# A change to a kernel

A Trainium2 kernel in raw Bass. Each change is traced through the code before it is run; then its result is given, and at the end why.

## The inputs

From the reference program:

~~~python
kernel_name = 'mk_conv_preact_d2_conv_nchw256_r4_c53013'
~~~

The reference program's inputs, by name, type and shape:

~~~text
x: float32 [4, 64, 24, 24]
L0_conv_w_off: float32 [18, 64, 3, 3]
L0_conv_b_off: float32 [18]
L0_conv_w_def: float32 [64, 64, 3, 3]
L0_conv_b_def: float32 [64]
L1_conv_w_off: float32 [27, 64, 3, 3]
L1_conv_b_off: float32 [27]
L1_conv_w: float32 [64, 64, 3, 3]
L1_conv_b: float32 [64]
L1_conv_gamma: float32 [64]
L1_conv_beta: float32 [64]
~~~

## The kernel

This version passes the check below. Parts that the changes do not touch are left out, as marked.

~~~python
from contextlib import ExitStack
import numpy as np
import concourse.bass as bass
from concourse import mybir
F32, F16, I32 = mybir.dt.float32, mybir.dt.float16, mybir.dt.int32
ALU = mybir.AluOpType
ACT = mybir.ActivationFunctionType
AX = mybir.AxisListType
B, C, H, W = 4, 64, 24, 24
HW = H * W
TAPS = 9
LAYERS = 2
PAIRS = B // 2
STAGES = LAYERS * PAIRS
HALF = HW // 2
PADW = W + 2
BANK = 512
GN_EPS = 1e-5
ROWS = 5
REACH = 2
SPAN = ROWS * W
BLOCKS = -(-H // ROWS)
BIG = 32.0
OFF = 27
NOFF = 2 * TAPS
OFF_LANES = 68
PX, BY, ONE, LO, PY = 27, 28, 31, 32, 59
MLO = 64
MASK_LANES = MLO + OFF
YLO = 64
YROWS = 2 * YLO
THIRD = 8
UNITS = STAGES * 3
UPX = THIRD * W
WINDOWS = THIRD + 2
SLOT = TAPS * W
CHUNKS = 4
AHEAD = 2
Y_AHEAD = 3
X_AHEAD = 4
XA_BUFS = 5
RING = 4
def first(t):
    return min(max(t - REACH, 0), H - ROWS)
def taps_of(w):
    rows = [ky for ky in range(3) if 0 <= w - ky < THIRD]
    return 3 * rows[0], 3 * rows[-1] + 3
CHUNK_WINDOWS = [(0, 8, 1, 9), (2, 3), (4, 5), (6, 7)]
CHUNK_AT = {0: 0, 1: 1, 2: 2, 3: 3}
W_AT = {5: (0, 1), 6: (2, 3), 7: (4, 5), 8: (6, 7, 8)}
def head():
    return [("stats", 0), ("aggr", 0), ("norm", 0), ("normed", 0), ("xt", (0, 0)), ("xt", (0, 1)), ("conv", (0, 0, 5)),
            ("stats", 1), ("aggr", 1), ("norm", 1), ("normed", 1), ("conv", (0, 5, 9)), ("offsets", 0),
            ("split", (0, 0, 4)), ("conv", (1, 0, 5)), ("y", (0, 0))]
def plan():
    at = {g: [] for g in range(-TAPS - X_AHEAD, UNITS * TAPS)}
    def put(g, name, arg):
        at[g].append((name, arg))
    def rows(m, j, g):
        put(g, "y", (m, j))
        rows_out(m, j, g + 1)
    def rows_out(m, j, g):
        if m >= PAIRS:
            put(g, "mask", (m, j))
        put(g, "y high", (m, j))
        put(g, "y low", (m, j))
    rows_out(0, 0, -13)
    put(-13, "conv", (1, 5, 9))
    put(-11, "largest", 0)
    put(-10, "flag", 0)
    put(-9, "xt", (1, 0))
    put(-8, "xt", (1, 1))
    put(-7, "offsets", 1)
    put(-4, "split", (1, 0, 1))
    put(-3, "split", (1, 1, 2))
    put(-2, "split", (1, 2, 3))
    put(-1, "split", (1, 3, 4))
    put(0, "largest", 1)
    put(1, "flag", 1)
    for j in range(3):
        for m in range(STAGES):
            if m or j:
                rows(m, j, 27 * (m - 1) + 13 + 9 * j)
    for m in range(PAIRS, STAGES):
        g = 27 * (m - 1)
        put(g, "aggr", m)
        put(g + 1, "norm", m)
        put(g + 2, "normed", m)
        put(g + 3, "xt", (m, 0))
        put(g + 4, "xt", (m, 1))
        for i, t0, t1 in ((3, 0, 1), (4, 1, 4), (5, 4, 5), (6, 5, 6), (7, 6, 7), (8, 7, 8), (9, 8, 9)):
            put(g + i, "conv", (m, t0, t1))
        put(g + 9, "offsets", m)
        put(g + 10, "split", (m, 0, 2))
        put(g + 11, "split", (m, 2, 4))
        put(g + 11, "sigmoid", m)
        put(g + 12, "mask split", (m, 0, 2))
        put(g + 13, "mask split", (m, 2, 4))
        put(g + 15, "largest", m)
        put(g + 16, "flag", m)
    g = 27 * (STAGES - 1)
    put(g, "final mean", 0)
    put(g + 1, "final var", 0)
    put(g + 2, "final out", 0)
    return at
PLAN = plan()
def sampled(g, ahead):
    n = g + TAPS + ahead
    return n if 0 <= n < UNITS * TAPS else None
def per_step(*samples):
    yield from head()
    for g, parts in PLAN.items():
        for name, ahead in samples:
            if (n := sampled(g, ahead)) is not None:
                yield name, n
        yield from parts
        if g % 27 == 26 and g > 0:
            yield "stage end", g // 27
def numbered(program, names):
    jobs, by = {}, []
    for name, arg in program:
        if name == "stage end":
            by.append(len(jobs))
        elif name in names:
            jobs[name, arg] = len(jobs)
    return jobs, by
BY_ACT, BY_DVE = ("x", "xt", "y"), ("s", "norm", "flag", "mask")
FILL, _ = numbered(per_step(("x", X_AHEAD), ("s", Y_AHEAD)), BY_ACT + BY_DVE)
ACT_TAKE, ACT_TAKES_BY = numbered(per_step(("x", X_AHEAD)), BY_ACT)
DVE_TAKE, DVE_TAKES_BY = numbered(per_step(("s", AHEAD)), BY_DVE)
IN_BANK = {r: job for job, r in FILL.items()}
JOB = {("conv", m): m for m in range(STAGES)}
JOB |= {(f"final {name}", p): STAGES + 2 * p + i for p in range(PAIRS) for i, name in enumerate(("mean", "var"))}
def constants():
    q_row, q_col = np.arange(SPAN) // W, np.arange(SPAN) % W
    ex = np.zeros((128, TAPS, 128), np.float16)
    ef = np.zeros((128, TAPS, 128), np.float16)
    em = np.zeros((128, TAPS, 128), np.float16)
    sel = np.zeros((128, TAPS, 128), np.float16)
    ey = np.zeros((128, 2, YLO), np.float16)
    my = np.zeros((128, 2, YLO), np.float16)
    for k in range(TAPS):
        rows = slice(ROWS * k, ROWS * (k + 1))
        ex[[2 * k + 1, LO + 2 * k + 1, PX], k, 0:SPAN] = 1
        ex[ONE, k, 0:SPAN] = k % 3 - 1 - q_col
        ef[[2 * k, LO + 2 * k, PY], k, 0:SPAN] = 1
        ef[ONE, k, 0:SPAN] = k // 3 - 1 - q_row
        em[[NOFF + k, MLO + NOFF + k], k, 0:SPAN] = 1
        ey[[2 * k, LO + 2 * k, BY + k // 3], :, rows] = 1
        ey[ONE, :, rows] = -np.arange(ROWS)
        my[[NOFF + k, MLO + NOFF + k], :, rows] = 1
        for part in range(2):
            for i in range(ROWS):
                sel[part * YLO + k * ROWS + i, k, 0:SPAN] = q_row == i
    soon = np.concatenate([a.reshape(128, -1) for a in (ey, my, ex, sel)], 1)
    late = np.concatenate([a.reshape(128, -1) for a in (ef, em)], 1)
    at = np.arange(128)
    same = at[:, None] // 2 == at[None, :] // 2
    ident = np.eye(128, dtype=np.float32)
    pair = np.where(same, 0.5, 0).astype(np.float32)
    diff = np.where(same, -0.5, 0).astype(np.float32) + ident
    block = np.where(at[:, None] // C == at[None, :] // C, 1 / C, 0).astype(np.float32)
    full = np.concatenate([ident, pair, diff, block], 1)
    low = (at >= YLO).astype(np.float32)
    cols = np.concatenate([low[:, None], np.tile(-ROWS * np.arange(BLOCKS, dtype=np.float32), (128, 1))], 1)
    p = np.arange(HW)
    r = p // W
    pos = np.stack([p % W] + [r + ky - 1 - np.clip(r + ky - 1 - REACH, 0, H - ROWS) for ky in range(3)] + [np.ones(HW), r])
    return soon, late, full, cols, np.repeat(pos.astype(np.float16)[:, None], 2, 1)
def build(nc, x, w_off, w_def, vecs, c_soon, c_late, c_full, c_pos, out):
    ctx = ExitStack()
    with ctx:
        def sb(name, shape, dt=F32):
            return ctx.enter_context(nc.sbuf_tensor(name, shape, dt))
        def sem(name):
            return ctx.enter_context(nc.semaphore(name))
        x_l = sb("x_l", [128, PAIRS, HW])
        x_mid = sb("x_mid", [128, PAIRS, HW])
        xn = [sb(f"xn{i}", [128, HW]) for i in range(2)]
        xpad = [sb(f"xpad{i}", [128, PADW * PADW]) for i in range(2)]
        xpad_v = [v[:, :].rearrange("p (h w) -> p h w", h=PADW) for v in xpad]
        w_o = [sb(f"w_o{l}", [128, TAPS, 64]) for l in range(LAYERS)]
        w_d = [sb(f"w_d{l}", [128, TAPS, 128]) for l in range(LAYERS)]
        vec = sb("vec", [128, 12])
        soon = sb("soon", [128, 2 * YROWS + 2 * TAPS * 128], F16)
        late = sb("late", [128, 2 * TAPS * 128], F16)
        full = sb("full", [128, 4 * 128])
        b_off = [vec[:, l:l + 1] for l in range(LAYERS)]
        b_def = [vec[:, 2 + l:3 + l] for l in range(LAYERS)]
        gamma, beta = vec[:, 4:5], vec[:, 5:6]
        low_y = vec[0:YROWS, 6:7]
        ident, pair_m, diff_m, block_m = (full[:, 128 * i:128 * (i + 1)] for i in range(4))
        def tables(v):
            return v.rearrange("p (k q) -> p k q", k=TAPS)
        ey, my = soon[:, 0:YROWS], soon[:, YROWS:2 * YROWS]
        ex = tables(soon[:, 2 * YROWS:2 * YROWS + TAPS * 128])
        sel = tables(soon[:, 2 * YROWS + TAPS * 128:])
        ef, em = tables(late[:, 0:TAPS * 128]), tables(late[:, TAPS * 128:])
        bn = sb("bn", [128, STAGES + PAIRS, 3, 6])
        chan = sb("chan", [128, STAGES, 2])
        group = sb("group", [128, STAGES, 3])
        gsq = sb("gsq", [128, STAGES])
        gvar = sb("gvar", [128, STAGES])
# ... lines 204 to 212 left out
        flag = sb("flag", [1, STAGES], I32)
        pos = [sb(f"pos{i}", [OFF_LANES, 2, HW], F16) for i in range(2)]
# ... lines 215 to 217 left out
        ya = sb("ya", [YROWS, 2 * UPX])
        yu = sb("yu", [YROWS, 2 * UPX])
        ym = sb("ym", [YROWS, 2 * UPX])
        yh = sb("yh", [YROWS, 2 * UPX], F16)
        ytent = [sb(f"ytent{i}", [YROWS, 2, UPX], F16) for i in range(2)]
        xa = sb("xa", [SPAN, XA_BUFS, 2 * UPX])
        s = [sb(f"s{i}", [SPAN, WINDOWS + THIRD, SLOT]) for i in range(2)]
        val = [sb(f"val{i}", [128, WINDOWS, SLOT]) for i in range(2)]
        zeros = sb("zeros", [1, HALF], F16)
        y = sb("y", [128, PAIRS, HW])
        fin = sb("fin", [128, PAIRS, 8])
        res = sb("res", [128, PAIRS, HW])
        g_ex, g_ef, g_em = (sb(n, [128, 128], F16) for n in ("g_ex", "g_ef", "g_em"))
# ... lines 231 to 233 left out
        ring = ctx.enter_context(nc.psum_tensor("ring", [128, RING, BANK], F32))
        ib, xb = ring[:, 0:2, :], ring[:, 2:4, :]
        vb = ctx.enter_context(nc.psum_tensor("vb", [128, 2, BANK], F32))
        ob = ctx.enter_context(nc.psum_tensor("ob", [128, 2, BANK], F32))
# ... lines 238 to 249 left out
        off_ready, omax_ready, flag_ready = sem("off_ready"), sem("omax_ready"), sem("flag_ready")
        pos_high, pos_low = sem("pos_high"), sem("pos_low")
        sig_ready, mask_high, mask_low = sem("sig_ready"), sem("mask_high"), sem("mask_low")
        yu_ready, yh_ready, ytent_ready = sem("yu_ready"), sem("yh_ready"), sem("ytent_ready")
        ring_full, act_took, dve_took = sem("ring_full"), sem("act_took"), sem("dve_took")
        xu_ready = sem("xu_ready")
        vb_full, val_ready = sem("vb_full"), sem("val_ready")
        sums_full, sums_taken = sem("sums_full"), sem("sums_taken")
        fin_stats, fin_var, fin_rstd, fin_ready = sem("fin_stats"), sem("fin_var"), sem("fin_rstd"), sem("fin_ready")
        relu_ready, res_ready, stored = sem("relu_ready"), sem("res_ready"), sem("stored")
        g_act, g_dve, g_pe, g_sum, g_out = ([sem(f"{n}{m}") for m in range(STAGES)]
                                            for n in ("g_act", "g_dve", "g_pe", "g_sum", "g_out"))
        block = ctx.enter_context(nc.Block())
        def where(m):
            return m // PAIRS, m % PAIRS
        def wait_full(eng, name, arg):
            if (name, arg) in FILL:
                eng.wait_ge(ring_full, FILL[name, arg] + 1)
            else:
                eng.wait_ge(t_full, JOB[name, arg] + 1)
        def wait_taken(eng, name, arg):
            if name in BY_ACT:
                eng.wait_ge(act_took, ACT_TAKE[name, arg] + 1)
            elif name in BY_DVE:
                eng.wait_ge(dve_took, DVE_TAKE[name, arg] + 1)
            else:
                eng.wait_ge(t_free, JOB[name, arg] + 1)
        def bank(name, arg):
            return ring[:, FILL[name, arg] % RING, :]
        def pos_wait(eng, m):
            eng.wait_ge(pos_high, 4 * (m + 1))
            eng.wait_ge(pos_low, 4 * (m + 1))
        def quarters(tile, m):
            for h in range(2):
                for i in range(2):
                    r = 64 * h + 32 * i
                    yield tile[r:r + OFF, :], i, slice(HALF * h, HALF * (h + 1))
        def shifted_wait(eng, m):
            eng.wait_ge(shifted_here[m % 2], 16 * 8 * (m // 2 + 1))
        def halves(v):
            return v.rearrange("p (h c) -> p h c", h=2)
        def g_steps(l):
            return 2 * (1 + BLOCKS + 1), 2 * (1 + l + 2 * BLOCKS), 2 * (1 + l + 2 * BLOCKS) + 1
        def conv_bank(m):
            return sums if m == 1 else tb
        def far(eng, m):
            eng.wait_ge(flag_ready, m + 1)
            return eng.value_load(flag[0:1, m:m + 1], min_val=0, max_val=1) != 0
        @block.sync
        def _(sp):
            def pair_of(a, p):
                return a[2 * p:2 * p + 2].rearrange("i c f -> (i c) f")
            sp.dma_start(x_l[:, 0, :], pair_of(x, 0)).then_inc(x_here[0], 16)
            sp.dma_start(w_o[0][:, :, :], w_off[0]).then_inc(wo_here[0], 16)
            sp.dma_start(x_l[:, 1, :], pair_of(x, 1)).then_inc(x_here[1], 16)
            sp.dma_start(soon[:, :], c_soon).then_inc(soon_here, 16)
            sp.wait_ge(cleared, 3)
            for i in range(2):
                sp.dma_start(pos[i][PX:ONE + 1, :, :], c_pos[0:5]).then_inc(pos_const, 16)
                sp.dma_start(pos[i][PY:PY + 1, :, :], c_pos[5:6]).then_inc(pos_const, 16)
            sp.wait_ge(cleared, 7)
            for l in range(LAYERS):
                for i in range(2):
                    sp.dma_start(w_d[l][64 * i:64 * i + 64, :, 64 * i:64 * i + 64], w_def[l]).then_inc(wd_here[l], 16)
                if l == 0:
                    sp.dma_start(w_o[1][:, :, :], w_off[1]).then_inc(wo_here[1], 16)
            sp.dma_start(late[:, :], c_late).then_inc(late_here, 16)
            def shifts(m):
                wait_taken(sp, "xt", (m, 1))
                for r in range(1, ROWS):
                    n = SPAN - W * r
                    a, b = blk[m % 2], shifted[m % 2]
                    sp.dma_start(b[0:n, :, r - 1, :], a[W * r:SPAN, 0:BLOCKS - 1, :]).then_inc(shifted_here[m % 2], 16)
                    sp.dma_start(b[n:SPAN, :, r - 1, :], a[0:W * r, 1:BLOCKS, :]).then_inc(shifted_here[m % 2], 16)
            for m in range(STAGES):
                shifts(m)
            for p in range(PAIRS):
                sp.wait_ge(res_ready, p + 1)
                sp.dma_start(pair_of(out, p), res[:, p, :]).then_inc(stored, 16)
            sp.wait_ge(stored, 16 * PAIRS)
        @block.gpsimd
        def _(pool):
            nc.gpsimd.memset(minus_half[:, :], -0.5).then_inc(cleared, 1)
            for i in range(2):
                nc.gpsimd.memset(pos[i][:, :, :].bitcast(F32), 0.0).then_inc(cleared, 1)
            for i in range(2):
                nc.gpsimd.memset(xpad[i][:, :], 0.0).then_inc(cleared, 1)
            for l in range(LAYERS):
                nc.gpsimd.memset(w_d[l][:, :, :], 0.0).then_inc(cleared, 1)
            for i in range(2):
                nc.gpsimd.memset(msk[i][:, :, :].bitcast(F32), 0.0).then_inc(cleared, 1)
            nc.gpsimd.memset(zeros[:, :], 0.0).then_inc(cleared, 1)
            def norm(m):
                pool.wait_ge(gvar_ready, m + 1)
                nc.gpsimd.tensor_tensor(rstd[:, m:m + 1], gvar[:, m:m + 1], minus_half[:, :], ALU.pow)\
                    .then_inc(rstd_ready, 1)
            def final_var(p):
                pool.wait_ge(fin_var, p + 1)
                nc.gpsimd.tensor_tensor(fin[:, p, 5:6], fin[:, p, 4:5], minus_half[:, :], ALU.pow).then_inc(fin_rstd, 1)
            def clamp(g):
                if (n := sampled(g, X_AHEAD)) is not None:
                    wait_taken(pool, "x", n)
                    v = xa[:, n % XA_BUFS, :]
                    nc.gpsimd.tensor_scalar(v, v, 1.0, 0.0, ALU.min, ALU.max).then_inc(xu_ready, 1)
            part = {"norm": norm, "final var": final_var}
            pool.wait_ge(cleared, 1)
            for name, a in head():
                if name in part:
                    part[name](a)
            for g, parts in PLAN.items():
                clamp(g)
# ... lines 361 to 365 left out
        def _(act):
            act.dma_start(full[:, :], c_full).then_inc(full_here, 16)
            act.dma_start(vec[:, :], vecs).then_inc(vec_here, 16)
            act.wait_ge(cleared, 1)
            nc.scalar.activation(warm[:, :], minus_half[:, :], ACT.Sigmoid).then_inc(warmed, 1)
            act.wait_ge(vec_here, 16)
            def transposed(a):
                m, i = a
                wait_full(act, "xt", a)
                v = bank("xt", a)
                if i:
                    nc.scalar.activation(blk[m % 2][0:HW - 4 * SPAN, 4, :], v[0:HW - 4 * SPAN, 0:128], ACT.Copy)\
                        .then_inc(act_took, 1)
                else:
                    nc.scalar.activation(blk[m % 2][:, 0:4, :], v[0:SPAN, :].rearrange("q (j c) -> q j c", j=4),
                                         ACT.Copy).then_inc(act_took, 1)
            def normed(m):
                act.wait_ge(xn_ready, m + 1)
                if m < 2:
                    act.wait_ge(cleared, 4 + m)
                else:
                    wait_full(act, "conv", m - 2)
                nc.scalar.activation(xpad_v[m % 2][:, 1:H + 1, 1:W + 1], xn[m % 2][:, :].rearrange("p (h w) -> p h w", h=H),
                                     ACT.Copy).then_inc(xpad_ready, 1)
            def offsets(m):
                l, p = where(m)
                wait_full(act, "conv", m)
                if m:
                    act.wait_ge(pos_low, 4 * m)
                    act.wait_ge(omax_ready, m)
                if m > PAIRS:
                    act.wait_ge(mask_low, 4 * (m - PAIRS))
                nc.scalar.activation(off[:, :], conv_bank(m)[:, 0:HALF], ACT.Identity, bias=b_off[l]).then_inc(t_free, 1)
            def split(a):
                m, q0, q1 = a
                act.wait_ge(cleared, 3)
                act.wait_ge(off_ready, 2 * m + 1)
                for v, i, c in list(quarters(off_h, m))[q0:q1]:
                    nc.scalar.activation(pos[m % 2][0:OFF, i, c], v, ACT.Copy).then_inc(pos_high, 1)
            def sigmoid(m):
                n = m - PAIRS
                wait_taken(act, "conv", m)
                if n:
                    act.wait_ge(mask_low, 4 * n)
                    act.wait_ge(mask_high, 4 * n)
                nc.scalar.activation(sig[:, :], off[:, :], ACT.Sigmoid).then_inc(sig_ready, 1)
                act.wait_ge(sig_ready, 2 * n + 1)
                nc.scalar.activation(sig_h[:, :], sig[:, :], ACT.Copy).then_inc(sig_ready, 1)
            def mask_split(a):
                m, q0, q1 = a
                act.wait_ge(cleared, 9)
                act.wait_ge(sig_ready, 2 * (m - PAIRS) + 2)
                for v, i, c in list(quarters(sig_h, m))[q0:q1]:
                    nc.scalar.activation(msk[m % 2][0:OFF, i, c], v, ACT.Copy).then_inc(mask_high, 1)
            def rows(a):
                m, j = a
                n = 3 * m + j
                wait_full(act, "y", a)
                if n:
                    act.wait_ge(yu_ready, n)
                nc.scalar.activation(ya[:, :], bank("y", a)[0:YROWS, 0:2 * UPX], ACT.Abs).then_inc(act_took, 1)
            def y_high(a):
                m, j = a
                n = 3 * m + j
                if n:
                    act.wait_ge(ytent_ready, n)
                if m < PAIRS:
                    act.wait_ge(yu_ready, n + 1)
                else:
                    wait_taken(act, "mask", a)
                nc.scalar.activation(yh[:, :], (yu if m < PAIRS else ym)[:, :], ACT.Identity, scale=low_y).then_inc(yh_ready, 1)
            def column_distances(g):
                if (n := sampled(g, X_AHEAD)) is not None:
                    wait_full(act, "x", n)
                    if n >= XA_BUFS:
                        wait_taken(act, "s", n - XA_BUFS)
                    nc.scalar.activation(xa[:, n % XA_BUFS, :], bank("x", n)[0:SPAN, 0:2 * UPX], ACT.Abs)\
                        .then_inc(act_took, 1)
            def values(g):
                u, k = divmod(g, TAPS)
                if g < 0 or k not in CHUNK_AT:
                    return
                c = CHUNK_AT[k]
                n = CHUNKS * u + c
                act.wait_ge(vb_full, n + 1)
                if u >= 2:
                    act.wait_ge(sums_full, u - 1)
                v = vb[:, n % 2, 0:2 * SLOT].rearrange("p (w c) -> p w c", w=2)
                d = val[u % 2]
                if c:
                    nc.scalar.activation(d[:, 2 * c:2 * c + 2, :], v, ACT.Copy).then_inc(val_ready, 1)
                else:
                    nc.scalar.activation(d[:, 0:2, 0:6 * W], v[:, :, 0:6 * W], ACT.Copy).then_inc(val_ready, 1)
                    nc.scalar.activation(d[:, THIRD:THIRD + 2, 3 * W:SLOT], v[:, :, 3 * W:SLOT], ACT.Copy)\
                        .then_inc(val_ready, 1)
            def sums_out(u):
                m, j = divmod(u, 3)
                l, p = where(m)
                if l:
                    act.wait_ge(sums_full, u + 1)
                    nc.scalar.activation(y[:, p, UPX * j:UPX * (j + 1)], sums[:, 0:UPX], ACT.Identity, bias=b_def[l])\
                        .then_inc(sums_taken, 1)
            def general(m):
# ... lines 469 to 471 left out
                with act.Fori(0, TAPS) as k:
# ... lines 473 to 477 left out
                    for i in range(2):
                        na1, np1 = na // 2, (np_ - 1) // 2
                        act.wait_ge(g_pe[m], np_ * k + np1 * i + 2)
                        nc.scalar.activation(halves(g_xt[:, :]), xb[0:SPAN, :, 0:HALF], ACT.Abs).then_inc(g_act[m], 1)
                        for j in range(BLOCKS):
                            act.wait_ge(g_pe[m], np_ * k + np1 * i + 3 + l + 2 * j)
                            if i or j:
                                act.wait_ge(g_dve[m], nd * k + (nd // 2) * i + 1 + l + 2 * j)
                            nc.scalar.activation(halves(g_yt[:, :]), ib[0:SPAN, :, 0:HALF], ACT.Abs,
                                                 bias=vec[0:SPAN, 7 + j:8 + j]).then_inc(g_act[m], 1)
                        act.wait_ge(g_pe[m], np_ * k + np1 * i + 2 + l + 2 * BLOCKS)
                        r = slice(64 * i, 64 * i + 64)
# ... lines 490 to 493 left out
                        .then_inc(g_out[m], 1)
                act.wait_ge(g_out[m], 1)
            def final_out(p):
                act.wait_ge(fin_ready, p + 1)
                nc.scalar.activation(res[:, p, :], y[:, p, :], ACT.Relu, scale=fin[:, p, 6:7], bias=fin[:, p, 7:8])\
                    .then_inc(relu_ready, 1)
            part = {"normed": normed, "xt": transposed, "offsets": offsets, "split": split, "sigmoid": sigmoid, "mask split": mask_split, "y": rows, "y high": y_high, "final out": final_out}
            for name, a in head():
                if name in part:
                    part[name](a)
            for g, parts in PLAN.items():
                column_distances(g)
                values(g)
# ... lines 507 to 516 left out
        def _(dve):
            count = [0]
            def then(ins):
                count[0] += 1
                ins.then_inc(dve_c, 1)
                dve.wait_ge(dve_c, count[0])
            def stats(m):
                dve.wait_ge(x_here[m], 16)
                for i in range(3):
                    nc.vector.bn_stats(bn[:, m, i, :], x_l[:, m, UPX * i:UPX * (i + 1)]).then_inc(dve_c, 1)
                    count[0] += 1
            def aggr(m):
                dve.wait_ge(dve_c, count[0])
                nc.vector.bn_aggr(chan[:, m, :], bn[:, m, :, :]).then_inc(stats_ready, 1)
            def norm(m):
                wait_full(dve, "norm", m)
                nc.vector.tensor_copy(group[:, m, :], bank("norm", m)[:, 0:3]).then_inc(dve_took, 1)
                wait_taken(dve, "norm", m)
                then(nc.vector.tensor_tensor(gsq[:, m:m + 1], group[:, m, 2:3], group[:, m, 2:3], ALU.mult))
                nc.vector.tensor_scalar(gvar[:, m:m + 1], group[:, m, 1:2], gsq[:, m:m + 1], GN_EPS, ALU.add, ALU.add)\
                    .then_inc(gvar_ready, 1)
            def source(m):
                return (x_mid if m >= PAIRS else x_l)[:, m % PAIRS, :]
            def normed(m):
                dve.wait_ge(rstd_ready, m + 1)
                if m >= 2:
                    dve.wait_ge(xpad_ready, m - 1)
                    wait_full(dve, "xt", (m - 2, 1))
                nc.vector.tensor_scalar(xn[m % 2][:, :], source(m), group[:, m, 0:1], rstd[:, m:m + 1], ALU.subtract, ALU.mult)\
                    .then_inc(xn_ready, 1)
            def split(a):
                m, q0, q1 = a
                if q0 == 0:
                    wait_taken(dve, "conv", m)
                    if m:
                        dve.wait_ge(pos_high, 4 * m)
                    nc.vector.tensor_scalar(off_h[:, :], off[:, :], -BIG, BIG, ALU.max, ALU.min).then_inc(off_ready, 1)
                    nc.vector.tensor_scalar(off_c[:, :], off[:, :], -BIG, BIG, ALU.max, ALU.min).then_inc(off_ready, 1)
                    dve.wait_ge(off_ready, 2 * m + 2)
                for (v, i, c), (high, _, _) in list(zip(quarters(off_c, m), quarters(off_h, m)))[q0:q1]:
                    nc.vector.tensor_tensor(pos[m % 2][LO:LO + OFF, i, c], v, high, ALU.subtract).then_inc(pos_low, 1)
            def mask_split(a):
                m, q0, q1 = a
                dve.wait_ge(cleared, 9)
                dve.wait_ge(sig_ready, 2 * (m - PAIRS) + 2)
                for (v, i, c), (high, _, _) in list(zip(quarters(sig, m), quarters(sig_h, m)))[q0:q1]:
                    nc.vector.tensor_tensor(msk[m % 2][MLO:MLO + OFF, i, c], v, high, ALU.subtract).then_inc(mask_low, 1)
            def largest(m):
                nc.vector.tensor_reduce(omax[:, m:m + 1], off[:, :], axis=AX.X, op=ALU.max, apply_absolute_value=True)\
                    .then_inc(omax_ready, 1)
            def find_far(m):
                wait_full(dve, "flag", m)
                v = bank("flag", m)[0:1, 0:128].rearrange("p (a k d) -> p a k d", a=4, k=16)[:, :, 0:TAPS, 0]
                nc.vector.tensor_reduce(oall[:, m:m + 1], v, axis=AX.XY, op=ALU.max).then_inc(dve_took, 1)
                wait_taken(dve, "flag", m)
                nc.vector.tensor_scalar(flag[:, m:m + 1], oall[:, m:m + 1], float(REACH), None, ALU.is_gt)\
                    .then_inc(flag_ready, 1)
            def rows(a):
                m, j = a
                n = 3 * m + j
                wait_taken(dve, "y", a)
                if n:
                    dve.wait_ge(ytent_ready, n)
                    dve.wait_ge(yh_ready, n)
                nc.vector.tensor_scalar(yu[:, :], ya[:, :], 1.0, 1.0, ALU.min, ALU.subtract).then_inc(yu_ready, 1)
            def masked(a):
                m, j = a
                wait_full(dve, "mask", a)
                dve.wait_ge(yu_ready, 3 * m + j + 1)
                nc.vector.tensor_tensor(ym[:, :], bank("mask", a)[0:YROWS, 0:2 * UPX], yu[:, :], ALU.mult)\
                    .then_inc(dve_took, 1)
            def y_low(a):
                m, j = a
                n = 3 * m + j
                dve.wait_ge(yh_ready, n + 1)
                if n >= 2:
                    wait_full(dve, "s", TAPS * (n - 1) - 1)
                d = ytent[n % 2][:, :, :].rearrange("p i c -> p (i c)")
                nc.vector.tensor_tensor(d, (yu if m < PAIRS else ym)[:, :], yh[:, :], ALU.subtract).then_inc(ytent_ready, 1)
            def sampling(g):
                if (n := sampled(g, AHEAD)) is not None:
                    u, k = divmod(n, TAPS)
                    if u >= 2 and k == 0:
                        dve.wait_ge(vb_full, CHUNKS * (u - 1))
                    dve.wait_ge(xu_ready, n + 1)
                    wait_full(dve, "s", n)
                    nc.vector.scalar_tensor_tensor(
                        out=s[u % 2][:, k // 3:k // 3 + 2 * THIRD, W * k:W * (k + 1)],
                        in0=xa[:, n % XA_BUFS, :].rearrange("q (r c) -> q r c", c=W), scalar=1.0,
                        in1=bank("s", n)[0:SPAN, 0:2 * UPX].rearrange("q (r c) -> q r c", c=W),
                        op0=ALU.subtract, op1=ALU.mult).then_inc(dve_took, 1)
            def residual(u):
                m, j = divmod(u, 3)
                l, p = where(m)
                if not l:
                    c = slice(UPX * j, UPX * (j + 1))
                    dve.wait_ge(vec_here, 16)
                    dve.wait_ge(sums_full, u + 1)
                    nc.vector.scalar_tensor_tensor(out=x_mid[:, p, c], in0=sums[:, 0:UPX], scalar=b_def[0],
                                                   in1=x_l[:, p, c], op0=ALU.add, op1=ALU.add).then_inc(sums_taken, 1)
            def summed_stats(u):
                m, j = divmod(u, 3)
                l, p = where(m)
                c = slice(UPX * j, UPX * (j + 1))
                dve.wait_ge(sums_taken, u + 1)
                v = (y if l else x_mid)[:, p, c]
                nc.vector.bn_stats(bn[:, PAIRS + m, j, :], v).then_inc(dve_c, 1)
                count[0] += 1
# ... lines 625 to 657 left out
            def final_mean(p):
                dve.wait_ge(dve_c, count[0])
                nc.vector.bn_aggr(fin[:, p, 0:2], bn[:, 2 * PAIRS + p, :, :]).then_inc(fin_stats, 1)
                wait_full(dve, "final mean", p)
                nc.vector.tensor_copy(fin[:, p, 2:4], tb[:, 0:2]).then_inc(t_free, 1)
                wait_taken(dve, "final mean", p)
                then(nc.vector.tensor_tensor(fin[:, p, 4:5], fin[:, p, 0:1], fin[:, p, 2:3], ALU.subtract))
                nc.vector.tensor_tensor(fin[:, p, 5:6], fin[:, p, 4:5], fin[:, p, 4:5], ALU.mult).then_inc(fin_stats, 1)
            def final_var(p):
                wait_full(dve, "final var", p)
                nc.vector.tensor_scalar(fin[:, p, 4:5], tb[:, 0:1], fin[:, p, 3:4], GN_EPS, ALU.add, ALU.add)\
                    .then_inc(t_free, 1)
                wait_taken(dve, "final var", p)
                dve.sem_inc(fin_var, 1)
                dve.wait_ge(fin_rstd, p + 1)
                then(nc.vector.tensor_scalar(fin[:, p, 6:7], fin[:, p, 5:6], gamma, None, ALU.mult))
                then(nc.vector.tensor_tensor(fin[:, p, 4:5], fin[:, p, 2:3], fin[:, p, 6:7], ALU.mult))
                nc.vector.tensor_scalar(fin[:, p, 7:8], fin[:, p, 4:5], -1.0, beta, ALU.mult, ALU.add).then_inc(fin_ready, 1)
            def final_out(p):
                dve.wait_ge(relu_ready, p + 1)
                nc.vector.tensor_tensor(res[:, p, :], res[:, p, :], x_mid[:, p, :], ALU.add).then_inc(res_ready, 1)
# ... lines 679 to 699 left out
        def _(pe):
            mm = nc.tensor.matmul
            def take(name, arg):
                if (name, arg) in FILL:
                    r = FILL[name, arg]
                    if r >= RING:
                        wait_taken(pe, *IN_BANK[r - RING])
                elif (name, arg) != ("conv", 1) and JOB[name, arg]:
                    pe.wait_ge(t_free, JOB[name, arg])
            def norm(m):
                pe.wait_ge(stats_ready, m + 1)
                take("norm", m)
                v = bank("norm", m)
                mm(v[:, 0:2], pair_m, chan[:, m, :], start=True, stop=True)
                mm(v[:, 2:3], diff_m, chan[:, m, 0:1], start=True, stop=True).then_inc(ring_full, 1)
            def transposes(a):
                m, i = a
                pe.wait_ge(xn_ready, m + 1)
                take("xt", a)
                v = bank("xt", a)
                for j in range(4, BLOCKS) if i else range(4):
                    n = min(ROWS, H - ROWS * j)
                    last = nc.tensor.transpose(v[0:W * n, 128 * (j % 4):128 * (j % 4) + 128],
                                               xn[m % 2][:, SPAN * j:SPAN * j + W * n], ident)
                last.then_inc(ring_full, 1)
# ... lines 725 to 738 left out
            def largest_offset(m):
                pe.wait_ge(omax_ready, m + 1)
                take("flag", m)
                nc.tensor.transpose(bank("flag", m)[0:1, 0:128], omax[:, m:m + 1], ident).then_inc(ring_full, 1)
            def rows(a):
                m, j = a
                l, p = where(m)
                pe.wait_ge(soon_here, 16)
                pe.wait_ge(pos_const, 64)
                pos_wait(pe, m)
                take("y", a)
                for d in range(2):
                    last = mm(bank("y", a)[64 * d:64 * d + 64, 0:2 * UPX], ey[0:OFF_LANES, 64 * d:64 * d + 64],
                              pos[m % 2][:, :, UPX * j:UPX * (j + 1)], start=True, stop=True)
                last.then_inc(ring_full, 1)
            def mask_rows(a):
                m, j = a
                pe.wait_ge(mask_high, 4 * (m - PAIRS + 1))
                pe.wait_ge(mask_low, 4 * (m - PAIRS + 1))
                take("mask", a)
                for d in range(2):
                    last = mm(bank("mask", a)[64 * d:64 * d + 64, 0:2 * UPX], my[0:MASK_LANES, 64 * d:64 * d + 64],
                              msk[m % 2][:, :, UPX * j:UPX * (j + 1)], start=True, stop=True)
                last.then_inc(ring_full, 1)
            def row_spread(n):
                u, k = divmod(n, TAPS)
                for d in range(2):
                    last = mm(bank("s", n)[64 * d:64 * d + 64, 0:2 * UPX], sel[:, k, 64 * d:64 * d + 64],
                              ytent[u % 2][:, :, :], start=True, stop=True)
                return last
            def spread(g):
                if (n := sampled(g, X_AHEAD)) is not None:
                    u, k = divmod(n, TAPS)
                    m, j = divmod(u, 3)
                    pos_wait(pe, m)
                    take("x", n)
                    for d in range(2):
                        last = mm(bank("x", n)[64 * d:64 * d + 64, 0:2 * UPX], ex[0:OFF_LANES, k, 64 * d:64 * d + 64],
                                  pos[m % 2][:, :, UPX * j:UPX * (j + 1)], start=True, stop=True)
                    last.then_inc(ring_full, 1)
                if (n := sampled(g, Y_AHEAD)) is not None:
                    pe.wait_ge(ytent_ready, n // TAPS + 1)
                    take("s", n)
                    row_spread(n).then_inc(ring_full, 1)
            def products(g):
                u, k = divmod(g, TAPS)
# ... lines 785 to 824 left out
            def clear_sums():
                for h in range(2):
                    mm(ob[:, h, 0:HALF], zeros[0:1, 0:128], zeros[0:1, 0:HALF], start=True, stop=False,
                       skip_group_check=True)
            def general(m):
# ... lines 830 to 839 left out
                with pe.Fori(0, TAPS) as k:
                    pe.wait_ge(g_sum[m], 4 * k + 4)
                    for i in range(2):
# ... lines 843 to 854 left out
                        for j in range(BLOCKS):
# ... lines 856 to 863 left out
                            for h in range(2):
                                last = mm(vb[64 * i:64 * i + 64, h, 0:HALF], blk[m % 2][0:q, j, 64 * i:64 * i + 64],
                                          g_s[0:q, HALF * h:HALF * (h + 1)], start=j == 0, stop=j == BLOCKS - 1,
                                          skip_group_check=True)
                            last.then_inc(g_pe[m], 1)
                        pe.wait_ge(g_act[m], na * k + na1 * (i + 1))
                    for h in range(2):
                        last = mm(ob[:, h, 0:HALF], g_w[:, :], g_v[:, HALF * h:HALF * (h + 1)], start=False, stop=False,
                                  skip_group_check=True)
                    last.then_inc(g_pe[m], 1)
                pe.wait_ge(g_out[m], 1)
                n = sampled(27 * m + 26, Y_AHEAD)
# ... lines 876 to 879 left out
            def final_mean(p):
                pe.wait_ge(fin_stats, 2 * p + 1)
                take("final mean", p)
                mm(tb[:, 0:2], block_m, fin[:, p, 0:2], start=True, stop=True).then_inc(t_full, 1)
            def final_var(p):
                pe.wait_ge(fin_stats, 2 * p + 2)
                take("final var", p)
                mm(tb[:, 0:1], block_m, fin[:, p, 5:6], start=True, stop=True).then_inc(t_full, 1)
            part = {"norm": norm, "xt": transposes, "conv": conv, "flag": largest_offset, "y": rows, "mask": mask_rows,
                    "final mean": final_mean, "final var": final_var}
            pe.wait_ge(full_here, 16)
            for name, a in head():
                if name in part:
                    part[name](a)
            for g, parts in PLAN.items():
# ... lines 895 to 905 left out
def kernel(x, L0_conv_w_off, L0_conv_b_off, L0_conv_w_def, L0_conv_b_def,
# ... lines 907 to 909 left out
    def off_rows(a):
        a = np.asarray(a)
        return np.tile(np.pad(a, (0, 32 - a.shape[0])), 4)
    def off_taps(w):
        w = np.asarray(w)
        t = np.zeros((2, C, TAPS, 2, 32), np.float32)
        for i in range(2):
            t[i, :, :, i, 0:w.shape[0]] = w.transpose(1, 2, 3, 0).reshape(C, TAPS, w.shape[0])
        return t.reshape(2 * C, TAPS, 64)
    def def_taps(w):
        return np.asarray(w).transpose(1, 2, 3, 0).reshape(C, TAPS, C)
    def twice(a):
        a = np.asarray(a)
        return np.concatenate([a, a], 0)
    soon, late, full, cols, pos = constants()
    vecs = np.stack([off_rows(L0_conv_b_off), off_rows(L1_conv_b_off), twice(L0_conv_b_def), twice(L1_conv_b),
                     twice(L1_conv_gamma), twice(L1_conv_beta)], 1)
    arrays = {
        "x": np.ascontiguousarray(np.asarray(x).reshape(B, C, HW)),
        "w_off": np.ascontiguousarray(np.stack([off_taps(L0_conv_w_off), off_taps(L1_conv_w_off)])),
        "w_def": np.ascontiguousarray(np.stack([def_taps(L0_conv_w_def), def_taps(L1_conv_w)])),
        "vecs": np.ascontiguousarray(np.concatenate([vecs, cols], 1)), "c_soon": soon, "c_late": late, "c_full": full,
        "c_pos": np.ascontiguousarray(pos),
    }
    nc = bacc.Bacc("TRN2", target_bir_lowering=False, num_devices=1)
    args = {n: nc.dram_tensor(n, a.shape, mybir.dt.from_np(a.dtype), kind="ExternalInput").ap() for n, a in arrays.items()}
    out = nc.dram_tensor("out", (B, C, HW), F32, kind="ExternalOutput").ap()
    build(nc, out=out, **args)
    r = run_bass_kernel_spmd(nc, [arrays], core_ids=[0])
    return r.results[0]["out"].reshape(B, C, H, W)
~~~

## The check

Each version is built for the chip and then run in the instruction-level simulator with its race detector on. The run must end, and the outputs must be finite and agree with the reference within bounds. A version can fail by a data race, a semaphore race, a deadlock, NaN or inf, wrong values, a read of memory that it has not written, or a refusal by the build. The simulator fills memory that was never written with NaN and refuses most reads of bytes that still belong to an earlier tile.

## Change 1, to the kernel above

~~~diff
--- before.py
+++ after.py
@@ -40,6 +40,7 @@
 X_AHEAD = 4
 XA_BUFS = 5
 RING = 4
+CT_TAPS = (0, 5, TAPS)
 def first(t):
     return min(max(t - REACH, 0), H - ROWS)
 def taps_of(w):
@@ -64,6 +65,11 @@
             put(g, "mask", (m, j))
         put(g, "y high", (m, j))
         put(g, "y low", (m, j))
+    for m in range(STAGES):
+        for j, g in ((1, 14), (2, 20)):
+            for b in range(2):
+                put(27 * (m - 1) + g, "c", (3 * m + j, b))
+            put(27 * (m - 1) + g, "columns", 3 * m + j)
     rows_out(0, 0, -13)
     put(-13, "conv", (1, 5, 9))
     put(-11, "largest", 0)
@@ -104,6 +110,8 @@
     put(g + 2, "final out", 0)
     return at
 PLAN = plan()
+def by_dma(u):
+    return 2 * (u // 3) + u % 3 - 1 if u % 3 else None
 def sampled(g, ahead):
     n = g + TAPS + ahead
     return n if 0 <= n < UNITS * TAPS else None
@@ -111,7 +119,7 @@
     yield from head()
     for g, parts in PLAN.items():
         for name, ahead in samples:
-            if (n := sampled(g, ahead)) is not None:
+            if (n := sampled(g, ahead)) is not None and (name != "x" or by_dma(n // TAPS) is None):
                 yield name, n
         yield from parts
         if g % 27 == 26 and g > 0:
@@ -124,10 +132,11 @@
         elif name in names:
             jobs[name, arg] = len(jobs)
     return jobs, by
-BY_ACT, BY_DVE = ("x", "xt", "y"), ("s", "norm", "flag", "mask")
+BY_ACT, BY_DVE = ("x", "c", "xt", "y"), ("s", "norm", "flag", "mask")
 FILL, _ = numbered(per_step(("x", X_AHEAD), ("s", Y_AHEAD)), BY_ACT + BY_DVE)
 ACT_TAKE, ACT_TAKES_BY = numbered(per_step(("x", X_AHEAD)), BY_ACT)
 DVE_TAKE, DVE_TAKES_BY = numbered(per_step(("s", AHEAD)), BY_DVE)
+CLAMP, _ = numbered(per_step(("x", X_AHEAD)), ("x", "c"))
 IN_BANK = {r: job for job, r in FILL.items()}
 JOB = {("conv", m): m for m in range(STAGES)}
 JOB |= {(f"final {name}", p): STAGES + 2 * p + i for p in range(PAIRS) for i, name in enumerate(("mean", "var"))}
@@ -137,6 +146,7 @@
     ef = np.zeros((128, TAPS, 128), np.float16)
     em = np.zeros((128, TAPS, 128), np.float16)
     sel = np.zeros((128, TAPS, 128), np.float16)
+    ec = np.zeros((128, 2, 128), np.float16)
     ey = np.zeros((128, 2, YLO), np.float16)
     my = np.zeros((128, 2, YLO), np.float16)
     for k in range(TAPS):
@@ -149,10 +159,14 @@
         ey[[2 * k, LO + 2 * k, BY + k // 3], :, rows] = 1
         ey[ONE, :, rows] = -np.arange(ROWS)
         my[[NOFF + k, MLO + NOFF + k], :, rows] = 1
+        b = int(k >= CT_TAPS[1])
+        own = slice(W * (k - CT_TAPS[b]), W * (k - CT_TAPS[b] + 1))
+        ec[[2 * k + 1, LO + 2 * k + 1, PX], b, own] = 1
+        ec[ONE, b, own] = k % 3 - 1 - np.arange(W)
         for part in range(2):
             for i in range(ROWS):
                 sel[part * YLO + k * ROWS + i, k, 0:SPAN] = q_row == i
-    soon = np.concatenate([a.reshape(128, -1) for a in (ey, my, ex, sel)], 1)
+    soon = np.concatenate([a.reshape(128, -1) for a in (ey, my, ec, ex, sel)], 1)
     late = np.concatenate([a.reshape(128, -1) for a in (ef, em)], 1)
     at = np.arange(128)
     same = at[:, None] // 2 == at[None, :] // 2
@@ -167,7 +181,7 @@
     r = p // W
     pos = np.stack([p % W] + [r + ky - 1 - np.clip(r + ky - 1 - REACH, 0, H - ROWS) for ky in range(3)] + [np.ones(HW), r])
     return soon, late, full, cols, np.repeat(pos.astype(np.float16)[:, None], 2, 1)
-def build(nc, x, w_off, w_def, vecs, c_soon, c_late, c_full, c_pos, out):
+def build(nc, x, w_off, w_def, vecs, c_soon, c_late, c_full, c_pos, tents, out):
     ctx = ExitStack()
     with ctx:
         def sb(name, shape, dt=F32):
@@ -182,7 +196,7 @@
         w_o = [sb(f"w_o{l}", [128, TAPS, 64]) for l in range(LAYERS)]
         w_d = [sb(f"w_d{l}", [128, TAPS, 128]) for l in range(LAYERS)]
         vec = sb("vec", [128, 12])
-        soon = sb("soon", [128, 2 * YROWS + 2 * TAPS * 128], F16)
+        soon = sb("soon", [128, 2 * YROWS + 2 * 128 + 2 * TAPS * 128], F16)
         late = sb("late", [128, 2 * TAPS * 128], F16)
         full = sb("full", [128, 4 * 128])
         b_off = [vec[:, l:l + 1] for l in range(LAYERS)]
@@ -193,8 +207,9 @@
         def tables(v):
             return v.rearrange("p (k q) -> p k q", k=TAPS)
         ey, my = soon[:, 0:YROWS], soon[:, YROWS:2 * YROWS]
-        ex = tables(soon[:, 2 * YROWS:2 * YROWS + TAPS * 128])
-        sel = tables(soon[:, 2 * YROWS + TAPS * 128:])
+        ec = soon[:, 2 * YROWS:2 * YROWS + 2 * 128].rearrange("p (b q) -> p b q", b=2)
+        ex = tables(soon[:, 2 * YROWS + 2 * 128:2 * YROWS + 2 * 128 + TAPS * 128])
+        sel = tables(soon[:, 2 * YROWS + 2 * 128 + TAPS * 128:])
         ef, em = tables(late[:, 0:TAPS * 128]), tables(late[:, TAPS * 128:])
         bn = sb("bn", [128, STAGES + PAIRS, 3, 6])
         chan = sb("chan", [128, STAGES, 2])
@@ -221,6 +236,8 @@
         yh = sb("yh", [YROWS, 2 * UPX], F16)
         ytent = [sb(f"ytent{i}", [YROWS, 2, UPX], F16) for i in range(2)]
         xa = sb("xa", [SPAN, XA_BUFS, 2 * UPX])
+        ct = sb("ct", [SPAN, 2, 2 * UPX])
+        xt = sb("xt", [SPAN, 2, TAPS, 2 * UPX])
         s = [sb(f"s{i}", [SPAN, WINDOWS + THIRD, SLOT]) for i in range(2)]
         val = [sb(f"val{i}", [128, WINDOWS, SLOT]) for i in range(2)]
         zeros = sb("zeros", [1, HALF], F16)
@@ -253,6 +270,7 @@
         yu_ready, yh_ready, ytent_ready = sem("yu_ready"), sem("yh_ready"), sem("ytent_ready")
         ring_full, act_took, dve_took = sem("ring_full"), sem("act_took"), sem("dve_took")
         xu_ready = sem("xu_ready")
+        ct_out, xt_here = sem("ct_out"), sem("xt_here")
         vb_full, val_ready = sem("vb_full"), sem("val_ready")
         sums_full, sums_taken = sem("sums_full"), sem("sums_taken")
         fin_stats, fin_var, fin_rstd, fin_ready = sem("fin_stats"), sem("fin_var"), sem("fin_rstd"), sem("fin_ready")
@@ -321,8 +339,23 @@
                     a, b = blk[m % 2], shifted[m % 2]
                     sp.dma_start(b[0:n, :, r - 1, :], a[W * r:SPAN, 0:BLOCKS - 1, :]).then_inc(shifted_here[m % 2], 16)
                     sp.dma_start(b[n:SPAN, :, r - 1, :], a[0:W * r, 1:BLOCKS, :]).then_inc(shifted_here[m % 2], 16)
-            for m in range(STAGES):
-                shifts(m)
+            def columns(u):
+                i = by_dma(u)
+                for b in range(2):
+                    lanes = W * (CT_TAPS[b + 1] - CT_TAPS[b])
+                    sp.wait_ge(xu_ready, CLAMP["c", (u, b)] + 1)
+                    sp.dma_start(tents[i, W * CT_TAPS[b]:W * CT_TAPS[b + 1], :], ct[0:lanes, b, :]).then_inc(ct_out, 16)
+                if i >= 2:
+                    wait_taken(sp, "s", TAPS * (3 * ((i - 2) // 2) + i % 2 + 2) - 1)
+                sp.wait_ge(ct_out, 32 * (i + 1))
+                for r in range(ROWS):
+                    sp.dma_start(xt[W * r:W * (r + 1), i % 2, :, :], tents[i].rearrange("(k q) f -> q k f", k=TAPS))\
+                        .then_inc(xt_here, 16)
+            for name, a in per_step():
+                if name == "xt" and a[1]:
+                    shifts(a[0])
+                elif name == "columns":
+                    columns(a)
             for p in range(PAIRS):
                 sp.wait_ge(res_ready, p + 1)
                 sp.dma_start(pair_of(out, p), res[:, p, :]).then_inc(stored, 16)
@@ -347,11 +380,16 @@
                 pool.wait_ge(fin_var, p + 1)
                 nc.gpsimd.tensor_tensor(fin[:, p, 5:6], fin[:, p, 4:5], minus_half[:, :], ALU.pow).then_inc(fin_rstd, 1)
             def clamp(g):
-                if (n := sampled(g, X_AHEAD)) is not None:
+                if ("x", n := sampled(g, X_AHEAD)) in FILL:
                     wait_taken(pool, "x", n)
-                    v = xa[:, n % XA_BUFS, :]
+                    v = xa[:, n % TAPS % XA_BUFS, :]
                     nc.gpsimd.tensor_scalar(v, v, 1.0, 0.0, ALU.min, ALU.max).then_inc(xu_ready, 1)
-            part = {"norm": norm, "final var": final_var}
+            def clamp_columns(a):
+                u, b = a
+                wait_taken(pool, "c", a)
+                v = ct[0:W * (CT_TAPS[b + 1] - CT_TAPS[b]), b, :]
+                nc.gpsimd.tensor_scalar(v, v, 1.0, 0.0, ALU.min, ALU.max).then_inc(xu_ready, 1)
+            part = {"norm": norm, "c": clamp_columns, "final var": final_var}
             pool.wait_ge(cleared, 1)
             for name, a in head():
                 if name in part:
@@ -435,12 +473,21 @@
                     wait_taken(act, "mask", a)
                 nc.scalar.activation(yh[:, :], (yu if m < PAIRS else ym)[:, :], ACT.Identity, scale=low_y).then_inc(yh_ready, 1)
             def column_distances(g):
-                if (n := sampled(g, X_AHEAD)) is not None:
+                if ("x", n := sampled(g, X_AHEAD)) in FILL:
                     wait_full(act, "x", n)
-                    if n >= XA_BUFS:
+                    if n % TAPS >= XA_BUFS:
                         wait_taken(act, "s", n - XA_BUFS)
-                    nc.scalar.activation(xa[:, n % XA_BUFS, :], bank("x", n)[0:SPAN, 0:2 * UPX], ACT.Abs)\
+                    elif n >= TAPS:
+                        wait_taken(act, "s", n - 2 * TAPS - 1)
+                    nc.scalar.activation(xa[:, n % TAPS % XA_BUFS, :], bank("x", n)[0:SPAN, 0:2 * UPX], ACT.Abs)\
                         .then_inc(act_took, 1)
+            def column_rows(a):
+                u, b = a
+                wait_full(act, "c", a)
+                if i := by_dma(u):
+                    act.wait_ge(ct_out, 32 * i)
+                lanes = W * (CT_TAPS[b + 1] - CT_TAPS[b])
+                nc.scalar.activation(ct[0:lanes, b, :], bank("c", a)[0:lanes, 0:2 * UPX], ACT.Abs).then_inc(act_took, 1)
             def values(g):
                 u, k = divmod(g, TAPS)
                 if g < 0 or k not in CHUNK_AT:
@@ -497,7 +544,7 @@
                 act.wait_ge(fin_ready, p + 1)
                 nc.scalar.activation(res[:, p, :], y[:, p, :], ACT.Relu, scale=fin[:, p, 6:7], bias=fin[:, p, 7:8])\
                     .then_inc(relu_ready, 1)
-            part = {"normed": normed, "xt": transposed, "offsets": offsets, "split": split, "sigmoid": sigmoid, "mask split": mask_split, "y": rows, "y high": y_high, "final out": final_out}
+            part = {"normed": normed, "xt": transposed, "c": column_rows, "offsets": offsets, "split": split, "sigmoid": sigmoid, "mask split": mask_split, "y": rows, "y high": y_high, "final out": final_out}
             for name, a in head():
                 if name in part:
                     part[name](a)
@@ -598,11 +645,17 @@
                     u, k = divmod(n, TAPS)
                     if u >= 2 and k == 0:
                         dve.wait_ge(vb_full, CHUNKS * (u - 1))
-                    dve.wait_ge(xu_ready, n + 1)
+                    i = by_dma(u)
+                    if i is None:
+                        dve.wait_ge(xu_ready, CLAMP["x", n] + 1)
+                        tent = xa[:, k % XA_BUFS, :]
+                    else:
+                        dve.wait_ge(xt_here, 16 * ROWS * (i + 1))
+                        tent = xt[:, i % 2, k, :]
                     wait_full(dve, "s", n)
                     nc.vector.scalar_tensor_tensor(
                         out=s[u % 2][:, k // 3:k // 3 + 2 * THIRD, W * k:W * (k + 1)],
-                        in0=xa[:, n % XA_BUFS, :].rearrange("q (r c) -> q r c", c=W), scalar=1.0,
+                        in0=tent.rearrange("q (r c) -> q r c", c=W), scalar=1.0,
                         in1=bank("s", n)[0:SPAN, 0:2 * UPX].rearrange("q (r c) -> q r c", c=W),
                         op0=ALU.subtract, op1=ALU.mult).then_inc(dve_took, 1)
             def residual(u):
@@ -766,8 +819,17 @@
                     last = mm(bank("s", n)[64 * d:64 * d + 64, 0:2 * UPX], sel[:, k, 64 * d:64 * d + 64],
                               ytent[u % 2][:, :, :], start=True, stop=True)
                 return last
+            def column_spread(a):
+                u, b = a
+                m, j = divmod(u, 3)
+                pos_wait(pe, m)
+                take("c", a)
+                for d in range(2):
+                    last = mm(bank("c", a)[64 * d:64 * d + 64, 0:2 * UPX], ec[0:OFF_LANES, b, 64 * d:64 * d + 64],
+                              pos[m % 2][:, :, UPX * j:UPX * (j + 1)], start=True, stop=True)
+                last.then_inc(ring_full, 1)
             def spread(g):
-                if (n := sampled(g, X_AHEAD)) is not None:
+                if ("x", n := sampled(g, X_AHEAD)) in FILL:
                     u, k = divmod(n, TAPS)
                     m, j = divmod(u, 3)
                     pos_wait(pe, m)
@@ -885,7 +947,7 @@
                 pe.wait_ge(fin_stats, 2 * p + 2)
                 take("final var", p)
                 mm(tb[:, 0:1], block_m, fin[:, p, 5:6], start=True, stop=True).then_inc(t_full, 1)
-            part = {"norm": norm, "xt": transposes, "conv": conv, "flag": largest_offset, "y": rows, "mask": mask_rows,
+            part = {"norm": norm, "xt": transposes, "c": column_spread, "conv": conv, "flag": largest_offset, "y": rows, "mask": mask_rows,
                     "final mean": final_mean, "final var": final_var}
             pe.wait_ge(full_here, 16)
             for name, a in head():
@@ -934,6 +996,7 @@
     nc = bacc.Bacc("TRN2", target_bir_lowering=False, num_devices=1)
     args = {n: nc.dram_tensor(n, a.shape, mybir.dt.from_np(a.dtype), kind="ExternalInput").ap() for n, a in arrays.items()}
     out = nc.dram_tensor("out", (B, C, HW), F32, kind="ExternalOutput").ap()
-    build(nc, out=out, **args)
+    tents = nc.dram_tensor("tents", (2 * STAGES, TAPS * W, 2 * UPX), F32).ap()
+    build(nc, tents=tents, out=out, **args)
     r = run_bass_kernel_spmd(nc, [arrays], core_ids=[0])
     return r.results[0]["out"].reshape(B, C, H, W)
~~~

### Trace

1. The diff, in its order.
- `CT_TAPS = (0, 5, TAPS)`: taps 0-4 and 5-8.
- `plan`: jobs `"c"` (two per unit) and `"columns"` at 27(m-1)+14 for j=1 and 27(m-1)+20 for j=2.
- `by_dma(u)`: None for j=0, else i = 2m+j-1. `per_step` drops "x" for those units.
- `BY_ACT` gains "c"; `CLAMP` numbers x and c.
- `constants`, `soon`, `ec`: a new [128, 2, 128] table.
- New buffers `ct`, `xt`, DRAM `tents`; semaphores `ct_out`, `xt_here`.
- SP: `columns(u)`, with `shifts` now called in plan order.
- Pool: `clamp` restricted, `clamp_columns` added. ACT: `xa` slot and waits changed, `column_rows` added. DVE: `sampling` reads `xa` or `xt`. PE: `column_spread`.

2. Table and shapes. `soon` is 256 + 256 + 2304 = 2816 columns. The concatenation order is ey, my, ec, ex, sel, which matches the slices. For b=0, `own` runs over columns 0..119; for b=1, 0..95. `ct[0:lanes]` with 120 and 96 lanes fills `tents` rows 0..119 and 120..215. Row 24k+q is the tent of tap k at source column q. The read `"(k q) f -> q k f"` gives [24, 9, 384], matching `xt[24r:24r+24, i % 2, :, :]`. The destination steps partitions in dim 0 only, and the last dim is contiguous. Five copies, r = 0..4, give all 120 lanes. This matches what `ex` gave, k%3-1-q_col with q_col = lane % 24. Shapes and values close.

3. Space. Growth is 3072 (`ct`) + 27648 (`xt`) + 512 (`soon`) = 31232 bytes. The printed buffers total about 154.8 KB per partition. Several allocations are left out, so the total cannot be formed; nothing printed shows an overflow of about 208 KiB.

4. Operand legality. The Abs activation reads PSUM in fp32 and writes SBUF. The Pool clamp touches only SBUF. DMAs touch SBUF and DRAM. The matmul takes K = 68 lanes, fp16, into 384 fp32 columns, inside one bank. The DVE operation reads `xt` from partition 0 and the other input from PSUM. All are legal.

5. Ring numbering. Does PE fill "c" in the order that `FILL` counts? `FILL` yields x, s, then the parts; `spread` issues x then s. The dispatcher below it is left out in part. `take("c", a)` waits for the owner four jobs back through `IN_BANK`, and `BY_ACT` now contains "c". `wait_full` uses the same table. ACT calls `column_distances(g)` first, which fits `ACT_TAKE`. Nothing printed is out of order.

6. Writing `xa`. Only units 0, 3, 6 and 9 use it. For k = 5..8, `wait_taken(act, "s", n - XA_BUFS)` covers the slot. For n = 27, k = 0, the last owner of slot 0 is n = 5; the wait names s job 8, later than 5. For n = 31, slot 4 was last owned by n = 4; the wait names 12. Could this deadlock? x 31 is issued at g = 18, while DVE takes s 12 at g = 1. Closed. `xu_ready` is incremented only by Pool, in `CLAMP` order, and DVE waits `CLAMP["x", n] + 1`.

7. `pos` read by "c". i=0 runs at g = -13, after the head's split of m=0; `pos_wait` covers both halves. For m=1 the splits end at g = -1 and "c" is at 14. For m=2 the splits end by step 27+11 and "c" is at 27+14. Overwriting `pos[0]` for m=2 needs conv 2 taken, which PE issued after its earlier reads, and the Trainium skill states that matmuls complete in program order. Closed.

8. `ct` and `ct_out`. The i=1 write by ACT waits `ct_out` ≥ 32. Can a mix of increments satisfy it? Only the two DMAs of i=0 have been issued at that point: those of i=1 follow `sp.wait_ge(ct_out, 32 * (i + 1))` of i=0, then the clamp of i=1. The read of `tents[i]` waits for both writes, total 32(i+1). Every threshold here means all issued DMAs. Closed.

9. `xt` slot reuse. For i=2, the wait names s job 9·(0+0+2)-1 = 17, the last tap of unit 1, the owner of slot 0. For i=3 it names 26, the last tap of unit 2. For i=6, (i-2)//2 = 2 gives 9·8-1 = 71, the last tap of unit 7, which is i=4. No overwrite while read. SP waits on 17 at step 14; DVE takes it at g = 6. No cycle.

10. `xt_here`. Each unit issues five DMAs of 16, so 80. DVE waits:
`dve.wait_ge(xt_here, 16 * ROWS * (i + 1))`
For i=0 the threshold is 80, for i=1 it is 160. Can the DMAs of i=1 be in flight while those of i=0 are not finished? SP issues i=0's five at g = -13 and does not wait for them. It then reaches `columns(2)` at g = -7, waits for `xu_ready` and `ct_out` ≥ 64, and issues five more on the same semaphore. The condition `if i >= 2` is false, so there is no wait on a consumer of i=0.

11. Does some other chain order the two groups? The only waiter on `xt_here` is DVE `sampling`. Unit 1 starts at n = 9, so g = 9-9-2 = -2. The c jobs of unit 2 are at g = -7. They need PE, ACT and Pool, and ring owners four jobs back. Around g = -7, s jobs are n = g+12 = 5 and DVE samples n = g+11 = 4, both unit 0. None depends on i=0 having landed. `ct_out` is raised by the writes to `tents` only. A chain that orders the increments is absent.

12. A middle trip: i=2 (unit 4) at g = 14 and i=3 (unit 5) at g = 20; unit 4 is first sampled at n = 36, g = 25. The wait of i=3 names s 26, which is unit 2 and proves `xt_here` ≥ 160, not 240. So the wait for 240 can again be met by four complete copies of i=2 plus increments from i=3. The last pair, i=6 and i=7, has the same form. Alternating slots `i % 2` protect the bytes, but both slots share one semaphore.

13. Is same-queue order a defence? The Trainium skill's page on DMA says completion is not FIFO per issuing engine, and that two in-flight DMAs sharing a semaphore let a wait pass before the earlier has landed; it asks for one semaphore per in-flight slot. So 80 on the shared count does not by itself say which copies raised it. The printed `shifted_here[m % 2]` has one semaphore per slot; `xt_here` does not.

14. Remaining places. `shifts` in plan order keeps m ascending; SP waits at "columns" only on jobs of earlier or the same step, so it does not block an earlier `shifts`. `general`, partly left out, uses the ring banks, and its printed parts are unchanged.

15. Weighing. Values, shapes, slots and progress hold. The fault is the wait on `xt_here`: increments from different DMA groups, not ordered with each other, can meet it. It exists at the first wait, threshold 80, and depends on no data. The same hole could be reported as a data race on `xt`, but the direct form is a wait that different increments can meet. The forecast is a semaphore race on `xt_here`. The remaining doubt is whether the detector counts copies issued from one queue as ordered.

Verdict before the run: it fails with a semaphore race (chance of passing: 17 in 100).

### Result

The version failed with a semaphore race.

~~~text
SemaphoreRace: DVE (I-1465) waits for semaphore $139 xt_here >= 80, which can be met by SP (I-82) (incremented it to 16), SP (I-83) (incremented it to 32), SP (I-84) (incremented it to 48), SP (I-85) (incremented it to 64), SP (I-86) (incremented it to 80) and also by SP (I-86) (incremented it to 80), SP (I-101) (incremented it to 96), SP (I-102) (incremented it to 112), SP (I-103) (incremented it to 128), SP (I-104) (incremented it to 144): on hardware the wait may pass after either.
~~~

## Trying a fix

Step 10 found it: DVE's wait for 80 on xt_here is unit 1's; SP I-82 to I-86 are its row copies, i=0, and I-101 to I-104 belong to i=1. Step 12 gives the later pairs. Each xt slot needs its own count.

~~~diff
--- before.py
+++ after.py
@@ -271,5 +271,5 @@
         ring_full, act_took, dve_took = sem("ring_full"), sem("act_took"), sem("dve_took")
         xu_ready = sem("xu_ready")
-        ct_out, xt_here = sem("ct_out"), sem("xt_here")
+        ct_out, xt_here = sem("ct_out"), [sem(f"xt_here{i}") for i in range(2)]
         vb_full, val_ready = sem("vb_full"), sem("val_ready")
         sums_full, sums_taken = sem("sums_full"), sem("sums_taken")
@@ -351,5 +351,5 @@
                 for r in range(ROWS):
                     sp.dma_start(xt[W * r:W * (r + 1), i % 2, :, :], tents[i].rearrange("(k q) f -> q k f", k=TAPS))\
-                        .then_inc(xt_here, 16)
+                        .then_inc(xt_here[i % 2], 16)
             for name, a in per_step():
                 if name == "xt" and a[1]:
@@ -651,5 +651,5 @@
                         tent = xa[:, k % XA_BUFS, :]
                     else:
-                        dve.wait_ge(xt_here, 16 * ROWS * (i + 1))
+                        dve.wait_ge(xt_here[i % 2], 16 * ROWS * (i // 2 + 1))
                         tent = xt[:, i % 2, k, :]
                     wait_full(dve, "s", n)
~~~

Each slot's five copies now reach 80 * (i // 2 + 1) alone. The next five on that semaphore follow SP's wait for the last s job of unit 1, 2, 4, 5, 7 or 8, and that job follows DVE's wait for the previous count. One more semaphore is used and no memory. ct_out stays: copies of i follow the wait for 32 * i. A hidden fault in left-out dispatch lines is the remaining risk. Chance of passing: 89 in 100.

The patched version passed the check.

The run confirms that the semaphore race is gone and that the check finds no second fault behind it; the patched version was not run on a chip. The patch cures the fault: the groups in different slots now each have their own count. It adds no wait and gives up no part of the change, only one more semaphore. Step 12's form also fits i=4 and i=5.

## Why change 1 failed

Where a wait counts DMA increments, as here, an increment that it did not count is safe only when ordered after the wait or after the increments it counted; i=1's were neither. The Trainium skill's page on DMA supplies the rest: completion is not FIFO per issuing engine. Before the change, DVE waited on `xu_ready`, which Pool's clamps alone raised, in order.

The trace in hindsight. The forecast was right, and for the real cause. Steps 10 and 11 decided it: the false `if i >= 2`, and no chain through `ct_out` or the ring that orders the increments. Step 13 supplied the rule and named the protected contrast, `shifted_here[m % 2]`. Those steps hold. Step 8's "Every threshold here means all issued DMAs" is too strong: at ACT's second wait for `32 * i`, the b=0 write of i to `tents` may already be in flight. The wait is still safe, because SP issues that write only after its own wait has seen the same count. Steps 3, 5 and 7 leaned partly on left-out lines (other buffers, the dispatcher, `conv`). The result settles step 15's doubt: the detector does not treat the increments of these copies, issued by SP, as ordered. The patched version passed with only the semaphore split and its threshold changed, which bears this out.

To carry over. When a change issues grouped DMAs for double-buffered slots, check whether the next group can be issued with its issuer ordered neither after the previous group's wait nor after the increments which that wait counts. If it can, a single cumulative semaphore is unsafe even from one queue. Either give each in-flight slot its own semaphore, or let the issuer wait for the previous full count first, as SP does on `ct_out`.
